# A change to a kernel

A Trainium2 kernel in raw Bass. Each change is traced through the code before it is run; then its result is given, and at the end why.

## The inputs

From the reference program:

~~~python
kernel_name = 'mk_decoder_postln_d1_seqx_r4_b8bfa3'
~~~

The reference program's inputs, by name, type and shape:

~~~text
x: float32 [4, 512, 256]
ctx_1024: float32 [4, 512, 256]
L0_attn_w_q: float32 [256, 256]
L0_attn_w_k: float32 [256, 256]
L0_attn_w_v: float32 [256, 256]
L0_attn_w_o: float32 [256, 256]
L0_xattn_w_sim: float32 [768]
L0_xattn_b_sim: float32 [1]
L0_xattn_W_qv: float32 [1024, 256]
L0_xattn_b_qv: float32 [256]
L0_ffn_router_w: float32 [160, 256]
L0_ffn_expert_bias: float32 [160]
L0_ffn_w_gate: float32 [160, 128, 256]
L0_ffn_w_down: float32 [160, 256, 128]
L0_ffn_w_gate_shared: float32 [128, 256]
L0_ffn_w_down_shared: float32 [256, 128]
~~~

## The kernel

This version passes the check below. Parts that the changes do not touch are left out, as marked.

~~~python
from contextlib import ExitStack
import concourse.bass as bass
from concourse import mybir
F32 = mybir.dt.float32
F32R = mybir.dt.float32r
BF16 = mybir.dt.bfloat16
I32 = mybir.dt.int32
U32 = mybir.dt.uint32
ALU = mybir.AluOpType
ACT = mybir.ActivationFunctionType
AX = mybir.AxisListType.X
P = 128
B, S, D = 4, 512, 256
DC = D // P
TT = S // P
HEADS, DH = 16, 16
HG = 4
NG = HEADS // HG
STEPS = B * NG
EXPERTS, TOP_K, INTER = 160, 8, 128
TOKENS = B * S
ROUTED_SCALE = 2.5
UNIT = 2 * P
UNITS = TOKENS * TOP_K // (P + 1) + 1
LATER = EXPERTS * P
POOL_ROWS = LATER + UNITS * UNIT
FILLS = 32
FILL_ROWS = POOL_ROWS // (FILLS * P)
assert FILLS * FILL_ROWS * P == POOL_ROWS
CODES = D + TOP_K
NAMES = CODES + TOP_K
ROW = NAMES + TOP_K
FAR = float(1 << 17)
BIG = float(1 << 20)
FIELD = 1 << 16
FIRST, MORE = 5, 2
ENTRIES = FIRST + MORE
SLOTS = FIRST + 2 * MORE
LISTED = 8
HALVES = 2
RING_E = HALVES * ENTRIES
PAGES_E = HALVES * SLOTS
BODIES = 32
KIND = (0, 1, None, 2, 3, None, 4)
PLACE_OF = (0, 1, FIRST, 2, 3, FIRST + 2, 4)
COLUMN = (0, 1, FIRST, 2, 3, FIRST + 1, 4)
LN_EPS = 1e-5
RING = 4
HALF = P // 2
def repeated(ap, at, count):
    shape = list(ap.shape)
    return ap.unsqueeze(at).broadcast_to(shape[:at] + [count] + shape[at:])
class At:
    def __init__(self, i, k, ring):
        self.i, self.k, self.ring = i, k, ring
        self.n = i * ring + k
        self.slot = k % ring
        self.fixed = isinstance(i, int)
    def back(self, by):
        return At(self.i, self.k - by, self.ring)
    def group(self, count):
        return self.i * (self.ring // count) + self.k // count
    def uses(self):
        return self.i + (self.k // self.ring + 1)
    def within(self, count):
        return not self.fixed or 0 <= self.n < count
    def first(self, count=1):
        return self.fixed and self.n < count
class Past(At):
    def __init__(self, i, k, ring):
        super().__init__(i, k, ring)
        self.fixed = False
    def within(self, count):
        return self.k < self.ring
    def back(self, by):
        return Past(self.i, self.k - by, self.ring)
def run_steps(eng, step, ring, first, rounds, last):
    for n in range(first):
        step(At(0, n, ring))
    with eng.Fori(0, rounds) as i:
        for k in range(first, first + ring):
            step(At(i, k, ring))
    for n in range(first + rounds * ring, last):
        step(At(0, n, ring))
def attend(nc, xt, wq, wk, wv, ident_d, Q, K, qd, kd, od, fill, pool, pool_filled, prefetch):
    NE = TT * HG
# ... lines 87 to 92 stand in the diff
        sem = lambda n: ctx.enter_context(nc.semaphore(n))
        V = sb("a_v", [P, B, TT, HEADS * 2 * DH])
        mx = sb("a_mx", [P, RING, TT, P])
        ident = sb("a_ident", [P, P])
        E = sb("a_e", [P, NE, S])
        hi = sb("a_hi", [P, NP, S], F32R)
        xT = E[:, 0:B * DC].rearrange("p (b c) s -> p b c s", b=B)
        Wq, Wk, Wv = (E[:, B * DC + n].rearrange("p (c d) -> p c d", c=DC) for n in range(3))
        lo = E[:, NE - NP:NE].bitcast(F32R)
        O, On, inv = sb("a_o", [P, S]), sb("a_on", [P, TT, HG, DH]), sb("a_inv", [P, TT, HG])
        psS = ctx.enter_context(nc.psum_tensor("a_psS", [P, 2, 2, S], F32))
        psT = ctx.enter_context(nc.psum_tensor("a_psT", [P, NT, S], F32))
        psO = ctx.enter_context(nc.psum_tensor("a_psO", [P, S], F32))
        const_in = sem("a_const_in")
        x_in = [sem(f"a_x_in{b}") for b in range(B)]
        w_in = [sem(f"a_w_in_{n}") for n in "qkv"]
        v_ones, mx_zero, fill_zero, shift_zero, shift_one = (
            sem(f"a_{n}") for n in ("v_ones", "mx_zero", "fill_zero", "shift_zero", "shift_one"))
        qk_made, v_made, hi_done, lo_done, v_done = (
            sem(f"a_{n}") for n in ("qk_made", "v_made", "hi_done", "lo_done", "v_done"))
        part_stored = [sem(f"a_part_stored{n}") for n in range(NP)]
        group_in = [sem(f"a_group_in{r}") for r in range(RING)]
        scored, maxed, turned, shifted0, shifted1 = (
            sem(f"a_{n}") for n in ("scored", "maxed", "turned", "shifted0", "shifted1"))
        rescored, expd, weighed = sem("a_rescored"), sem("a_expd"), sem("a_weighed")
        o_copied, o_turned, divided, stored = sem("a_o_copied"), sem("a_o_turned"), sem("a_divided"), sem("a_stored")
        inverted = sem("a_inverted")
        LOADS = 10
        LAST = STEPS + 3
        run = lambda eng, step: run_steps(eng, step, RING, RING, (STEPS - RING) // RING - 1, LAST)
        block = ctx.enter_context(nc.Block())
        @block.sync
        def _(sp):
            sp.dma_start(Wq, wq).then_inc(w_in[0], 16)
            sp.dma_start(xT[:, 0], xt[0]).then_inc(x_in[0], 16)
            sp.dma_start(Wk, wk).then_inc(w_in[1], 16)
            sp.dma_start(Wv, wv).then_inc(w_in[2], 16)
            for b in range(1, B):
                sp.dma_start(xT[:, b], xt[b]).then_inc(x_in[b], 16)
            sp.dma_start(ident[:], ident_d).then_inc(const_in, 16)
            def store_parts(b):
                for n in range(NP):
                    to = (qd, kd)[n // 2][2 * b + n % 2].rearrange("s e h g q -> s (e h g) q")
                    for part, (src, done) in enumerate(((hi, hi_done), (lo, lo_done))):
                        sp.wait_ge(done, NP * b + n + 1)
                        sp.dma_start(to[part], src[:, n].bitcast(F32)).then_inc(part_stored[n], 16)
            def load(at):
                if at.fixed and at.n % NG == 0 and at.n < RING + 1:
                    for n in range(NP):
                        sp.wait_ge(part_stored[n], 16 * 2 * (1 if at.n == 0 else B))
                if not at.first(RING):
                    sp.wait_ge(rescored, NE * (at.n - (RING - 1)))
                rows = lambda a, s0, s1, u: a[bass.ds(at.group(2), 1), s0:s1, :, u::2, at.k % 2].rearrange(
                    "a s e h q -> (a s e) h q")
                here = group_in[at.slot]
                for u in range(2):
                    at0 = HALF * u
                    Qf, Kf = Q[:, at.slot, u::2].bitcast(F32), K[:, at.slot, u::2].bitcast(F32)
                    sp.dma_start(Qf[at0:at0 + 2 * DH], rows(qd, 0, 2, u)).then_inc(here, 16)
                    sp.dma_start(Qf[at0 + 2 * DH:at0 + 3 * DH], rows(qd, 1, 2, u)).then_inc(here, 16)
                    sp.dma_start(Qf[at0 + 3 * DH:at0 + 4 * DH], rows(qd, 0, 1, u)).then_inc(here, 16)
                    sp.dma_start(Kf[at0:at0 + 2 * DH], rows(kd, 0, 2, u)).then_inc(here, 16)
                    sp.dma_start(Kf[at0 + 2 * DH:at0 + 4 * DH], rows(kd, 0, 2, u)).then_inc(here, 16)
            for b in range(B):
                store_parts(b)
                if b == 1:
                    load(At(0, 0, RING))
            def step(at):
                if at.back(-1).within(STEPS):
                    load(at.back(-1))
                if at.back(3).within(STEPS):
                    sp.wait_ge(divided, at.n - 2)
                    g = at.back(3)
                    cols = slice(g.slot * HG * DH, (g.slot + 1) * HG * DH)
                    sp.dma_start(od[bass.ds(g.uses() - 1, 1), :, :, cols].rearrange("a p t e -> (a p) t e"),
                                 On[:].rearrange("p t h e -> p t (h e)")).then_inc(stored, 16)
                if at.first():
                    sp.wait_ge(fill_zero, 1)
                if at.within(STEPS):
                    for i in range(FILLS // STEPS):
                        row = (at.n * (FILLS // STEPS) + i) * (FILL_ROWS * P)
                        sp.dma_start(pool[bass.ds(row, FILL_ROWS * P)].rearrange("(p k) r -> p (k r)", p=P),
                                     fill[:]).then_inc(pool_filled, 16)
                if at.fixed and at.n == STEPS:
                    prefetch(sp)
            run(sp, step)
            sp.wait_ge(stored, 16 * STEPS)
        @block.gpsimd
        def _(pool_eng):
            ones = V[:].rearrange("p b t (h e) -> p (b t h) e", e=2 * DH)[:, :, DH:]
            nc.gpsimd.memset(ones, 1.0).then_inc(v_ones, 1)
            nc.gpsimd.memset(fill[:], 0.0).then_inc(fill_zero, 1)
            nc.gpsimd.memset(mx[:], 0.0).then_inc(mx_zero, 1)
            pool_eng.wait_ge(v_ones, 1)
            pool_eng.wait_ge(fill_zero, 1)
            pool_eng.wait_ge(mx_zero, 1)
            for hh in range(HG):
                row = HALF * (1 - hh % 2) + 2 * DH * (hh // 2)
                nc.gpsimd.memset(K[main(1 - hh % 2), :, hh].bitcast(F32), 0.0).then_inc(shift_zero, 1)
                pool_eng.wait_ge(shift_zero, hh + 1)
                nc.gpsimd.memset(K[row:row + 1, :, hh].bitcast(F32), 1.0).then_inc(shift_one, 1)
                pool_eng.wait_ge(shift_one, hh + 1)
        @block.tensor
        def _(pe):
            def project(b):
                pe.wait_ge(x_in[b], 16)
                for n, (W, j) in enumerate(((Wq, 0), (Wq, 1), (Wk, 0), (Wk, 1))):
                    pe.wait_ge(w_in[n // 2], 16)
                    if b >= 1:
                        pe.wait_ge(lo_done, NP * (b - 1) + n + 1)
                    for c in range(DC):
                        last = nc.tensor.matmul(psS[:, n // 2, n % 2], W[:, c, j * P:(j + 1) * P], xT[:, b, c],
                                                start=c == 0, stop=c == DC - 1)
                    last.then_inc(qk_made, 1)
                pe.wait_ge(w_in[2], 16)
                for t in range(TT):
                    i = b * TT + t
                    if i >= NT:
                        pe.wait_ge(v_done, i - NT + 1)
                    for c in range(DC):
                        last = nc.tensor.matmul(psT[:, i % NT, 0:D], xT[:, b, c, t * P:(t + 1) * P], Wv[:, c],
                                                start=c == 0, stop=c == DC - 1)
                    last.then_inc(v_made, 1)
            def score(at, i):
                qt, pair = divmod(i, 2)
                if at.first() and i < 2:
                    pe.wait_ge(lo_done, NP * (B - 1) + 2 * (i + 1))
                else:
                    pe.wait_ge(maxed, at.n * TILE_PAIRS + (i - 1))
                for u in range(2):
                    hh = 2 * pair + u
                    last = nc.tensor.matmul(psS[:, pair, 1 - u], Q[main(u), at.slot, hh, qt * P:(qt + 1) * P],
                                            K[main(u), at.slot, hh], start=True, stop=True)
                last.then_inc(scored, 1)
            def turn_maxima(at):
# ... lines 228 to 259 stand in the diff
                    last = nc.tensor.matmul(psO[rows], V[:, at.n // NG, kt, head * 2 * DH:(head + 1) * 2 * DH],
# ... lines 261 to 269 stand in the diff
                scoring, turning, finishing, ending = (a.within(STEPS) for a in (at, m, f, g))
                if finishing:
                    pe.wait_ge(shifted0, f.n + 1)
# ... lines 273 to 295 stand in the diff
            for n in range(LAST):
                step(At(0, n, RING))
        @block.scalar
        def _(act):
            def split(b):
                for n in range(NP):
                    if b >= 1:
                        act.wait_ge(part_stored[n], 16 * 2 * b)
                    act.wait_ge(qk_made, NP * b + n + 1)
                    nc.scalar.activation(hi[:, n], psS[:, n // 2, n % 2], ACT.Copy).then_inc(hi_done, 1)
                for t in range(TT):
                    act.wait_ge(v_made, TT * b + t + 1)
                    if b == 0 and t == 0:
                        act.wait_ge(v_ones, 1)
                    nc.scalar.activation(V[:, b, t].rearrange("p (h e) -> p h e", h=HEADS)[:, :, 0:DH],
                                         psT[:, (b * TT + t) % NT, 0:D].rearrange("p (h e) -> p h e", h=HEADS),
# ... lines 312 to 318 stand in the diff
                if not at.first():
                    act.wait_ge(o_turned, at.n)
                nc.scalar.activation(O[:], psO[:], ACT.Copy).then_inc(o_copied, 1)
            def step(at):
                m, f, g = at.back(1), at.back(2), at.back(3)
                turning, finishing, ending = (a.within(STEPS) for a in (m, f, g))
                if finishing and f.first():
                    for n in range(NP):
                        act.wait_ge(part_stored[n], 16 * 2 * B)
                for i in range(NE):
                    if finishing:
# ... lines 330 to 339 stand in the diff
            run(act, step)
        @block.vector
        def _(dve):
            def split(b):
                for n in range(NP):
                    if b >= 1:
                        dve.wait_ge(part_stored[n], 16 * 2 * b)
                    dve.wait_ge(hi_done, NP * b + n + 1)
                    nc.vector.tensor_tensor(lo[:, n], psS[:, n // 2, n % 2], hi[:, n].bitcast(F32),
                                            ALU.subtract).then_inc(lo_done, 1)
            def divide(at):
# ... lines 351 to 363 stand in the diff
                    if at.within(STEPS):
                        qt, pair = divmod(i, 2)
                        dve.wait_ge(scored, at.n * TILE_PAIRS + (i + 1))
                        if at.first() and i == 0:
# ... lines 368 to 377 stand in the diff
        return range(const_in.num, inverted.num + 1)
class Order:
    def __init__(self, eng, sem):
        self.eng, self.sem, self.n = eng, sem, 0
    def do(self, ins):
        self.n += 1
        ins.then_inc(self.sem, 1)
    def sync(self, but=0):
        self.eng.wait_ge(self.sem, self.n - but)
    def hold(self):
        self.sync()
        self.n += 1
        self.eng.sem_inc(self.sem, 1)
MAGIC = float(0x5F3759DF)
def statistics(nc, o, h, st, mv, v, y, shift, t, ready):
    y, shift = y[:, 0:TT], shift[:, 0:TT]
    for i in range(TT):
        ready(i)
        o.do(nc.vector.bn_stats(st[:, i], h[:, i]))
    o.hold()
    for i in range(TT):
        o.do(nc.vector.bn_aggr(mv[:, i], st[:, i]))
    o.sync()
    o.do(nc.vector.tensor_scalar(v[:, 0], mv[:, :, 1], LN_EPS, None, ALU.add))
    o.sync()
    o.do(nc.vector.tensor_scalar(y.bitcast(I32), v[:, 0].bitcast(I32), 1, None, ALU.arith_shift_right))
    o.do(nc.vector.tensor_scalar(v[:, 1], v[:, 0], -0.5, None, ALU.mult))
    o.sync()
    o.do(nc.vector.tensor_scalar(y.bitcast(I32), y.bitcast(I32), -1.0, MAGIC, ALU.mult, ALU.add))
    o.sync()
    for _ in range(3):
        o.do(nc.vector.tensor_tensor(t, y, y, ALU.mult))
        o.sync()
        o.do(nc.vector.tensor_tensor(t, t, v[:, 1], ALU.mult))
        o.sync()
        o.do(nc.vector.scalar_tensor_tensor(y, t, 1.5, y, ALU.add, ALU.mult))
        o.sync()
    o.do(nc.vector.scalar_tensor_tensor(shift, mv[:, :, 0], -1.0, y, ALU.mult, ALU.mult))
    o.sync()
def normalize(nc, out, h, y, shift, done):
    for i in range(TT):
        nc.scalar.activation(out[:, i], h[:, i], ACT.Identity, scale=y[:, i:i + 1],
                             bias=shift[:, i:i + 1]).then_inc(done, 1)
CONSTS = {"ident": P, "below": P, "far": EXPERTS, "home": EXPERTS, "expert": EXPERTS, "field": EXPERTS, "entry": 3, "slot": TOP_K * TT}
COL = {}
for _name, _n in CONSTS.items():
    COL[_name] = slice(sum(CONSTS[k] for k in COL), sum(CONSTS[k] for k in COL) + _n)
N_CONST = sum(CONSTS.values())
class MixInputs:
    def __init__(self, nc, ctx, consts, wo, wqv, wr, w, cols, rowsb, x, ctx_t, ctx_r):
        sb = lambda n, s: ctx.enter_context(nc.sbuf_tensor(n, s, F32))
        self.C, self.Wo, self.Wqv = sb("m_c", [P, N_CONST]), sb("m_wo", [P, DC, D]), sb("m_wqv", [P, 4 * DC, D])
        self.Wr = sb("m_wr", [P, DC, EXPERTS])
        self.Ws = sb("m_ws", [P, DC * INTER + D])
        self.Cols = sb("m_cols", [P, DC * 2 + 1])
        self.Rb = sb("m_rowsb", [P, 2 * D + EXPERTS])
        self.X, self.CT, self.CR = sb("m_x", [P, TT, D]), sb("m_ct", [P, DC, S]), sb("m_cr", [P, TT, D])
        self.const_in, self.weights_in, self.x_in, self.ct_in, self.cr_in = (
            ctx.enter_context(nc.semaphore(f"m_{n}")) for n in ("const_in", "weights_in", "x_in", "ct_in", "cr_in"))
        self.sources = consts, wo, wqv, wr, w, cols, rowsb, x, ctx_t, ctx_r
    def load(self, sp):
        consts, wo, wqv, wr, w, cols, rowsb, x, ctx_t, ctx_r = self.sources
        for dst, src in ((self.C, consts), (self.Wo, wo), (self.Cols, cols), (self.Rb, rowsb)):
            sp.dma_start(dst[:], src).then_inc(self.const_in, 16)
        sp.dma_start(self.X[:], x[0]).then_inc(self.x_in, 16)
        sp.dma_start(self.CT[:], ctx_t[0]).then_inc(self.ct_in, 16)
        sp.dma_start(self.CR[:], ctx_r[0]).then_inc(self.cr_in, 16)
        for dst, src in ((self.Wqv, wqv), (self.Wr, wr), (self.Ws, w[EXPERTS])):
            sp.dma_start(dst[:], src).then_inc(self.weights_in, 16)
def mix(nc, inputs, x, ctx_t, ctx_r, od, rows, place, dispatch, last_sent, tables, w, pool_filled, x2d, spent):
    with ExitStack() as ctx:
        sb = lambda n, s, d=F32: ctx.enter_context(nc.sbuf_tensor(n, s, d))
        sem = lambda n: ctx.enter_context(nc.semaphore(n))
        C, Wo, Wqv, Wr, Ws, Cols, Rb = (
            inputs.C, inputs.Wo, inputs.Wqv, inputs.Wr, inputs.Ws, inputs.Cols, inputs.Rb)
        X, CT, CR = inputs.X, inputs.CT, inputs.CR
        const_in, weights_in, x_in, ct_in, cr_in = (
            inputs.const_in, inputs.weights_in, inputs.x_in, inputs.ct_in, inputs.cr_in)
        ones, below = sb("m_ones", [P, P], BF16), sb("m_below", [P, P], BF16)
        ones32, ones_row = sb("m_ones32", [P, P]), sb("m_ones160", [P, EXPERTS])
        O = sb("m_o", [P, TT, D])
# ... lines 459 to 465 left out
        y, shift = sb("m_y", [P, 2 * TT]), sb("m_shift", [P, 2 * TT])
# ... lines 467 to 484 left out
        within, chosen_row = step1, step2
# ... lines 486 to 494 left out
        ident = C[:, COL["ident"]]
# ... lines 496 to 516 left out
        def _(sp):
            def load_o(b):
                sp.dma_start(O[:], od[b]).then_inc(o_in, 16)
# ... lines 520 to 542 left out
            for h in range(HALVES):
                listed = tables.half(h)
# ... lines 545 to 563 left out
        def _(pe):
# ... lines 565 to 567 left out
            def turn(src, bank, done, ready=None, at=0):
                for t in range(TT):
                    if ready is not None:
                        pe.wait_ge(ready, at + (t + 1))
                    for c in range(DC):
                        last = nc.tensor.transpose(ps[:, bank + c, t * P:(t + 1) * P],
                                                   src[:, t, c * P:(c + 1) * P], ident)
                last.then_inc(done, 1)
            def turn_heads(b):
                pe.wait_ge(o_in, b * 16 + 16)
                turn(O, 0, o_turned)
            def project_heads(b):
# ... lines 580 to 582 left out
                for t in range(TT):
                    nc.tensor.matmul(h[:, t], ident, X[:, t], start=True, stop=False)
# ... lines 585 to 611 left out
            def step(n, part_b, part_c, part_a):
# ... lines 613 to 632 left out
                def turn_row(i):
# ... lines 634 to 636 left out
                    for j in range(TT):
                        last = nc.tensor.transpose(ps[:, 6 + i % 2, j * P:(j + 1) * P],
                                                   A[:, i, j * P:(j + 1) * P], ident)
# ... lines 640 to 651 left out
                nc.tensor.transpose(ps[0:1, 4, 0:P], um[:], ident).then_inc(um_turned, 1)
# ... lines 653 to 679 left out
                for t in range(TT):
                    if t == 1 and part_a:
                        turn_heads(n + 1)
                    nc.tensor.matmul(h[:, t], ident, X1b[:, t], start=True, stop=False)
# ... lines 684 to 709 left out
        def _(act):
            act.wait_ge(const_in, 16 * 4)
            nc.scalar.activation(below[:], C[:, COL["below"]], ACT.Copy).then_inc(below_set, 1)
            w2, w3 = Cols[:, 0:DC], Cols[:, DC:2 * DC]
            def copy_heads(b):
                act.wait_ge(o_turned, b + 1)
                for c in range(DC):
                    last = nc.scalar.activation(OT[:, c], ps[:, c], ACT.Copy)
                last.then_inc(ot_done, 1)
            def copy_x1(b):
                act.wait_ge(x1_turned, b + 1)
                for c in range(DC):
                    nc.scalar.activation(ET[:, c], ps[:, c], ACT.Identity, scale=w3[:, c:c + 1], bias=w2[:, c:c + 1])
                    last = nc.scalar.activation(X1T[:, c], ps[:, c], ACT.Copy)
                last.then_inc(x1t_done, 1)
            def start(b):
                copy_heads(b)
                act.wait_ge(measured, b + 1)
                normalize(nc, X1, two(2), y, shift, normed)
                copy_x1(b)
            def step(n, part_b, part_c, part_a):
                tile = lambda t: n * TT + (t + 1)
                if part_b:
                    def exp_row(i):
                        act.wait_ge(row_maxed, tile(i))
                        nc.scalar.activation(A[:, i], ps[:, 4 + i % 2], ACT.Exp, bias=nmax[:, i:i + 1],
                                             accum_out=rsum[:, i:i + 1]).then_inc(row_expd, 1)
                    def scale_row(i):
                        act.wait_ge(row_inverted, tile(i))
                        nc.scalar.activation(A[:, i], A[:, i], ACT.Copy, scale=rinv[:, i:i + 1]).then_inc(row_scaled, 1)
                    def copy_row(i):
                        act.wait_ge(row_turned, tile(i))
                        nc.scalar.activation(AT[:, :, i * P:(i + 1) * P],
                                             ps[:, 6 + i % 2].rearrange("p (j q) -> p j q", j=TT),
                                             ACT.Copy).then_inc(at_done, 1)
# ... lines 745 to 754 left out
                    nc.scalar.activation(eb[:], u[:], ACT.Exp, bias=ng[:]).then_inc(eb_done, 1)
                if part_b:
                    for c in range(DC):
                        act.wait_ge(hq_made, DC * n + (c + 1))
                        nc.scalar.activation(HQ[:, c], ps[:, c], ACT.Copy).then_inc(hq_done, 1)
# ... lines 760 to 766 left out
                normalize(nc, rows[:, n % 2, :, 0:D], two(4), y[:, TT:], shift[:, TT:], normed2)
                act.wait_ge(x2_turned, n + 1)
                for c in range(DC):
                    last = nc.scalar.activation(X2T[:, c], ps[:, 6 + c], ACT.Copy)
                last.then_inc(x2t_done, 1)
                if part_a:
                    act.wait_ge(measured, n + 2)
                    normalize(nc, X1, two(2), y, shift, normed)
# ... lines 775 to 782 left out
        def _(dve):
            dve.wait_ge(const_in, 16 * 4)
            dve.wait_ge(ones_set, 3)
            nc.vector.tensor_copy(slots[:], C[:, COL["slot"]].rearrange("p (t k) -> p t k", t=TT)).then_inc(state_set, 1)
# ... lines 787 to 797 left out
            def measure_heads(b):
                statistics(nc, o1, two(2), st, mv, v, y, shift, t4[:], lambda t: dve.wait_ge(projected, b * TT + ((t | 1) + 1)))
                dve.sem_inc(measured, 1)
            def use_x1(b):
                dve.wait_ge(normed, TT * (b + 1))
                o1.do(nc.vector.tensor_tensor(X1b[:], X1[:], repeated(bqv, 1, TT), ALU.add))
                for t in range(TT):
                    o1.do(nc.vector.tensor_tensor_reduce(out=junk1[:], in0=X1[:, t], in1=w1b, scale=1.0, scalar=0.0,
# ... lines 806 to 810 left out
            def step(n, part_b, part_c, part_a):
# ... lines 812 to 816 left out
                def logits():
                    dve.wait_ge(routed, n + 1)
                    for t in range(0, TT, 2):
                        last = nc.vector.tensor_tensor(lg[:, t:t + 2], two(4)[:, t:t + 2, 0:EXPERTS],
                                                       repeated(ebias, 1, 2), ALU.add)
# ... lines 822 to 848 left out
                def pack():
                    dve.wait_ge(mask_done, n)
                    do(nc.vector.tensor_tensor(chosen[:], pr[:], mask[:], ALU.mult))
                    do(nc.vector.tensor_tensor(field[:], repeated(C[:, COL["field"]], 1, TT), mask[:], ALU.mult))
# ... lines 853 to 859 left out
                def unpack():
# ... lines 861 to 874 left out
                    do(nc.vector.tensor_tensor(rows[:, u_, :, D:CODES], prob8[:].bitcast(F32), repeated(winv[:], 2, TOP_K),
                                               ALU.mult))
                    sync()
                def count_rows():
                    dve.wait_ge(ranked, n)
                    for t in range(0, TT, 2):
                        ts = slice(t, t + 2)
                        do(nc.vector.tensor_tensor(rank[:, ts], before[:, ts, 0:EXPERTS], repeated(count[:], 1, 2), ALU.add))
# ... lines 883 to 885 left out
                def grow():
# ... lines 887 to 897 left out
                    first = 0.0 if b == 0 else ends[:, b - 1, EXPERTS - 1:]
                    do(nc.vector.tensor_tensor_scan(ends[:, b], ones_row[:], grown[:], first, ALU.mult, ALU.add))
# ... lines 900 to 905 left out
                    do(nc.vector.scalar_tensor_tensor(step1[:], rank[:], float(P), repeated(shift1[:], 1, TT), ALU.is_ge, ALU.mult))
                    do(nc.vector.tensor_tensor(step2[:], rank[:], repeated(limit[:], 1, TT), ALU.is_ge))
                    sync()
                    do(nc.vector.tensor_tensor(step2[:], step2[:], repeated(shift2[:], 1, TT), ALU.mult))
# ... lines 910 to 920 left out
                    do(nc.vector.tensor_tensor(key[:], repeated(C[:, COL["far"]], 1, TT), rank[:], ALU.subtract))
# ... lines 922 to 932 left out
                def list_entries():
# ... lines 934 to 937 left out
                    do(nc.vector.tensor_scalar(within[:], starts[:], at[:, 2:3], None, ALU.is_le))
                    sync()
                    do(nc.vector.scalar_tensor_tensor(within[:], ends[:], at[:, 2:3], within[:], ALU.is_le, ALU.subtract))
# ... lines 941 to 945 left out
                    do(nc.vector.scalar_tensor_tensor(chosen_row[:], within[:], -1.0, repeated(C[:, COL["expert"]], 1, TT),
                                                      ALU.mult, ALU.mult, accum_out=listed[:, 2:3]))
                    sync()
                    for i in range(3):
                        do(nc.vector.tensor_scalar(spread[:, i], ident, listed[:, i:i + 1], None, ALU.mult))
# ... lines 951 to 1040 left out
                if part_b:
                    statistics(nc, o1, two(4), st, mv, v, y[:, TT:], shift[:, TT:], t4[:],
# ... lines 1043 to 1055 left out
class Tables:
    def __init__(self, nc, ctx):
        self.nc = nc
        sb = lambda n, s, d: ctx.enter_context(nc.sbuf_tensor(n, s, d))
# ... lines 1060 to 1064 left out
    def half(self, h):
        return self.nc.values_load_multi_w_load_instructions(
            self.entry[0:1, bass.ds(h, 1)].rearrange("a h e -> a (h e)"), engines=[mybir.EngineType.SP], min_val=0,
            max_val=EXPERTS, skip_runtime_bounds_check_because="every entry is an expert's number or the shared expert's")[1]
    def load_weights(self, sp, w, slot, e):
        return sp.dma_start(self.W[:, slot], w[bass.ds(e, 1)].rearrange("a p n -> (a p) n")).then_inc(self.w_in[slot], 16)
def experts(nc, tokens, tables, last_sent, w, pool, contrib):
    ORDERED = 5
    pages_of = [1 if KIND[j] is not None else 2 for j in range(ENTRIES)]
    pages_before = [sum(pages_of[:j]) for j in range(ENTRIES)]
    at_half = lambda at: at.i * HALVES + at.k // ENTRIES
    at_entry = lambda at: at.slot % ENTRIES
    pages = lambda at: pages_of[at_entry(at)]
    page = lambda at: at.slot // ENTRIES * SLOTS + PLACE_OF[at_entry(at)]
    pages_done = lambda at: at.i * PAGES_E + at.k // ENTRIES * SLOTS + pages_before[at_entry(at)]
    half = lambda at: at.slot // ENTRIES
    ALL = BODIES * RING_E
    with ExitStack() as ctx:
        sb = lambda n, s, d=F32: ctx.enter_context(nc.sbuf_tensor(n, s, d))
        sem = lambda n: ctx.enter_context(nc.semaphore(n))
        ident, ident_in = tokens.ident, tokens.ident_in
        W, w_in = tables.W, tables.w_in
        X, Y = sb("e_x", [P, PAGES_E, ROW]), sb("e_y", [P, PAGES_E, D])
        weight, dest = sb("e_weight", [P, PAGES_E]), sb("e_dest", [P, PAGES_E], U32)
        same, chosen_w, chosen_d = (sb(f"e_{n}", [P, SLOTS, TOP_K]) for n in ("same", "chosen_w", "chosen_d"))
        slot = sb("e_slot", [P, SLOTS])
# ... lines 1091 to 1110 left out
        def _(sp):
            sp.dma_start(ident[:], tokens.ident_d).then_inc(ident_in, 16)
            listed = {}
            def load_rows(at, e):
                n, j = pages(at), COLUMN[at_entry(at)]
                row = e * P if j < FIRST else LATER + (at_half(at) * MORE + (j - FIRST)) * UNIT
                sp.dma_start(X[:, page(at):page(at) + n],
                             pool[bass.ds(row, n * P)].rearrange("(p k) r -> p k r", k=n)).then_inc(x_in[at.slot], 16)
            def step(at):
                h, j = half(at), at_entry(at)
                if j == 0:
                    listed[h] = tables.half(at_half(at))
                v = listed[h][COLUMN[j]]
                if at.first(RING_E):
# ... lines 1125 to 1135 left out
                tables.load_weights(sp, w, at.slot, v)
# ... lines 1137 to 1139 left out
        def _(pe):
            pe.wait_ge(ident_in, 16)
            def step(at):
                if at.within(ALL):
                    pe.wait_ge(x_in[at.slot], 16 * at.uses())
                    if not at.first(2):
                        pe.wait_ge(xt_done, at.n - 1)
                    n = pages(at)
                    for c in range(DC):
                        for k in range(n):
                            last = nc.tensor.transpose(psX[:, at.k % 2, (c * n + k) * P:(c * n + k + 1) * P],
                                                       X[:, page(at) + k, c * P:(c + 1) * P], ident[:])
                    last.then_inc(turned, 1)
                f = at.back(1)
                if f.within(ALL):
                    pe.wait_ge(w_in[f.slot], 16 * f.uses())
                    pe.wait_ge(xt_done, at.n)
                    if not f.first(2):
                        pe.wait_ge(silu_done, at.n - 2)
                    n = pages(f) * P
                    for c in range(DC):
                        last = nc.tensor.matmul(psG[:, f.k % 2, 0:n], W[:, f.slot, c * INTER:(c + 1) * INTER],
                                                XT[:, f.k % 2, c * n:(c + 1) * n], start=c == 0, stop=c == DC - 1)
                    last.then_inc(gated, 1)
                f = at.back(2)
                if f.within(ALL):
                    pe.wait_ge(silu_done, at.n - 1)
                    if not f.first(2):
                        pe.wait_ge(y_done, pages_done(at.back(3)))
                    for k in range(pages(f)):
                        last = nc.tensor.matmul(psY[:, f.k % 2, k * D:(k + 1) * D], G[:, f.k % 2, k * P:(k + 1) * P],
                                                W[:, f.slot, DC * INTER:], start=True, stop=True)
# ... lines 1172 to 1174 left out
        def _(dve):
            def pick(at, part):
                h, hn = half(at), at_half(at)
                slots = slice(h * SLOTS, (h + 1) * SLOTS)
                if part == 0:
                    for r in range(h * ENTRIES, (h + 1) * ENTRIES):
                        dve.wait_ge(x_in[r], 16 * at.uses())
                    nc.vector.tensor_tensor(same[:], X[:, slots, NAMES:ROW].bitcast(I32),
                                            repeated(tables.expert[:, bass.ds(hn, 1)].rearrange("p h s -> p (h s)"), 2, TOP_K),
# ... lines 1184 to 1189 left out
                if part == 2:
                    dve.wait_ge(picking, hn * ORDERED + 3)
                    if not at.first(RING_E):
                        dve.wait_ge(sent[h], 16 * SLOTS * (at.uses() - 1))
                    nc.vector.tensor_reduce(weight[:, slots], chosen_w[:], AX, ALU.add).then_inc(picking, 1)
                    nc.vector.tensor_reduce(slot[:], chosen_d[:], AX, ALU.add).then_inc(picking, 1)
                    dve.wait_ge(picking, hn * ORDERED + 5)
                    nc.vector.tensor_scalar(dest[:, slots], slot[:], BIG, None, ALU.add).then_inc(picked, 1)
            def step(at):
                dve.wait_ge(turned, at.n + 1)
                if not at.first(2):
# ... lines 1201 to 1207 left out
        def _(act):
            def step(at):
                f = at.back(1)
                if f.within(ALL):
                    act.wait_ge(gated, at.n)
                    if not f.first(2):
# ... lines 1214 to 1216 left out
                f = at.back(2)
                if f.within(ALL):
# ... lines 1219 to 1221 left out
                    for k in range(pages(f)):
                        nc.scalar.activation(Y[:, page(f) + k], psY[:, f.k % 2, k * D:(k + 1) * D], ACT.Copy,
                                             scale=weight[:, page(f) + k:page(f) + k + 1]).then_inc(y_done, 1)
            run(act, step, 2)
        @block.gpsimd
        def _(pool_eng):
            def step(at):
                f = at.back(2)
                if f.within(ALL):
                    for k in range(pages(f)):
                        pool_eng.wait_ge(y_done, pages_done(f) + (k + 1))
                        pool_eng.sem_inc(sending, 1)
                        nc.gpsimd.indirect_dma_start(
# ... lines 1235 to 1237 left out
                            oob_is_err=False).then_inc(sent[half(f)], 16)
# ... lines 1239 to 1241 left out
class Tokens:
    def __init__(self, nc, ctx, ident_d, x2d):
        self.ident = ctx.enter_context(nc.sbuf_tensor("c_ident", [P, P], F32))
        self.X = ctx.enter_context(nc.sbuf_tensor("c_x", [P, B, TT, D], F32))
        self.ident_in = ctx.enter_context(nc.semaphore("c_ident_in"))
        self.x_in = [ctx.enter_context(nc.semaphore(f"c_x_in{b}")) for b in range(B)]
# ... lines 1248 to 1251 left out
def combine(nc, tokens, contrib, out):
    RING = 2
    with ExitStack() as ctx:
        sb = lambda n, s, d=F32: ctx.enter_context(nc.sbuf_tensor(n, s, d))
        sem = lambda n: ctx.enter_context(nc.semaphore(n))
        Cn = sb("c_c", [P, RING, TT, TOP_K, D])
        X, ident, ident_in, x_in = tokens.X, tokens.ident, tokens.ident_in, tokens.x_in
        H, Y = sb("c_h", [P, RING, TT, D]), sb("c_y", [P, RING, TT, D])
        st, mv, v = sb("c_st", [P, TT, 6]), sb("c_mv", [P, TT, 2]), sb("c_v", [P, 2, TT])
        y, shift, t4 = sb("c_rstd", [P, RING, TT]), sb("c_shift", [P, RING, TT]), sb("c_t4", [P, TT])
# ... lines 1262 to 1279 left out
        def _(pe):
            pe.wait_ge(ident_in, 16)
            for b in range(B):
                r = b % RING
                pe.wait_ge(x_in[b], 16)
                for t in range(TT):
# ... lines 1286 to 1288 left out
                    nc.tensor.matmul(bank, ident[:], X[:, b, t], start=True, stop=False)
                    pe.wait_ge(c_in[r * TT + t], 16 * (b // RING + 1))
                    for k in range(TOP_K // 2):
                        last = nc.tensor.matmul(bank, ident[:], Cn[:, r, t, k], start=False, stop=k == TOP_K // 2 - 1)
                    last.then_inc(summed, 1)
        @block.scalar
        def _(act):
            for b in range(B):
# ... lines 1297 to 1300 left out
                normalize(nc, Y[:, r], H[:, r], y[:, r], shift[:, r], normed)
# ... lines 1302 to 1306 left out
        def _(dve):
            o = Order(dve, ordered)
            for b in range(B):
# ... lines 1310 to 1319 left out
                statistics(nc, o, H[:, r], st, mv, v, y[:, r], shift[:, r], t4[:],
                           lambda t: dve.wait_ge(added, TT * b + t + 1))
                dve.sem_inc(measured, 1)
def decoder_layer(nc, xt, x, ctx_t, ctx_r, wq, wk, wv, wo, wqv, wr, cols, rowsb, w, consts, out):
    dram = lambda n, s, d=F32: nc.dram_tensor(n, s, d, kind="Internal").ap()
    qd, kd = (dram(n, [STEPS // 2, 2, DH, HG, 2, S]) for n in ("q_parts", "k_parts"))
# ... lines 1326 to 1328 left out
    with ExitStack() as ctx:
        pool_filled = ctx.enter_context(nc.semaphore("pool_filled"))
        inputs = MixInputs(nc, ctx, consts, wo, wqv, wr, w, cols, rowsb, x, ctx_t, ctx_r)
        with ExitStack() as heads:
            Q, K = (heads.enter_context(nc.sbuf_tensor(n, [P, RING, HG, S], F32R)) for n in ("a_q", "a_k"))
            fill = heads.enter_context(nc.sbuf_tensor("fill", [P, FILL_ROWS * ROW], F32))
            spent = attend(nc, xt, wq, wk, wv, consts[:, COL["ident"]], Q, K, qd, kd, od, fill, pool, pool_filled,
# ... lines 1336 to 1348 left out
        tokens = Tokens(nc, ctx, consts[:, COL["ident"]], x2d)
        experts(nc, tokens, tables, last_sent, w, pool, contrib)
        combine(nc, tokens, contrib, out)
def constants(np):
    c = np.zeros((P, N_CONST), np.float32)
    p = np.arange(P)
    c[:, COL["ident"]] = np.eye(P)
# ... lines 1356 to 1363 left out
    c[:, COL["slot"]] = ((p[:, None, None] + P * t[:, None]) * TOP_K + k - BIG).reshape(P, -1)
    return {"consts": c}
def kernel(**inputs):
# ... lines 1367 to 1373 left out
    by_step = lambda a: chunked(a.T.reshape(D, DC, 2, HG, DH).transpose(0, 1, 4, 3, 2).reshape(D, D))
# ... lines 1375 to 1398 left out
~~~

## The check

Each version is built for the chip and then run in the instruction-level simulator with its race detector on. The run must end, and the outputs must be finite and agree with the reference within bounds. A version can fail by a data race, a semaphore race, a deadlock, NaN or inf, wrong values, a read of memory that it has not written, or a refusal by the build. The simulator fills memory that was never written with NaN and refuses most reads of bytes that still belong to an earlier tile.

## Change 1, to the kernel above

~~~diff
--- before.py
+++ after.py
@@ -87,6 +87,9 @@
     NT = 3
     TILE_PAIRS = TT * HG // 2
     NP = 4
+    TURNED = 1
+    BANK = [(k + (k >= 4) + (k >= 6)) % NT for k in range(NE)]
+    BEFORE = [None] * 3 + [0, 2, 3, 4, 5, None, 6, 7, 8, 9, 10, 11, 12]
     main = lambda u: slice(HALF * u, HALF * (u + 1))
     with ExitStack() as ctx:
         sb = lambda n, s, d=F32: ctx.enter_context(nc.sbuf_tensor(n, s, d))
@@ -228,32 +231,33 @@
                 pe.wait_ge(maxed, TILE_PAIRS * (at.n + 1))
                 if at.first():
                     pe.wait_ge(mx_zero, 1)
+                    pe.wait_ge(v_done, B * TT)
                 else:
-                    pe.wait_ge(shifted0, at.n)
-                    pe.wait_ge(shifted1, at.n)
-                if at.back(2).within(STEPS):
-                    pe.wait_ge(divided, at.n - 1)
+                    pe.wait_ge(expd, (at.n - 1) * NE + 2)
                 for qt in range(TT):
-                    last = nc.tensor.transpose(psO[:, qt * P:(qt + 1) * P], mx[:, at.slot, qt], ident[:])
+                    last = nc.tensor.transpose(psT[:, TURNED, qt * P:(qt + 1) * P], mx[:, at.slot, qt], ident[:])
                 last.then_inc(turned, 1)
-            def rescore(at, kt, half):
-                for i in (kt * HG + 2 * half, kt * HG + 2 * half + 1):
-                    if i >= NT:
-                        pe.wait_ge(expd, at.n * NE + (i - NT + 1))
-                    elif at.first():
-                        pe.wait_ge(v_done, B * TT - (NT - 1 - i))
-                    elif i == 0:
-                        pe.wait_ge(expd, at.n * NE)
-                    nc.tensor.matmul(psT[:, i % NT], K[:, at.slot, i % HG, kt * P:(kt + 1) * P],
-                                     Q[:, at.slot, i % HG], start=True, stop=True).then_inc(rescored, 1)
+            def rescore(at, k):
+                m, g = at.back(-1), at.back(1)
+                if k < NT:
+                    if at.first():
+                        pe.wait_ge(v_done, B * TT)
+                    else:
+                        pe.wait_ge(expd, at.n * NE - (NT - 1 - k))
+                elif BEFORE[k] is not None:
+                    pe.wait_ge(expd, at.n * NE + BEFORE[k] + 1)
+                elif g.within(STEPS):
+                    pe.wait_ge(divided, g.n + 1)
+                else:
+                    pe.wait_ge(shifted0, m.n + 1)
+                    pe.wait_ge(shifted1, m.n + 1)
+                kt, hh = divmod(k, HG)
+                nc.tensor.matmul(psT[:, BANK[k]], K[:, at.slot, hh, kt * P:(kt + 1) * P],
+                                 Q[:, at.slot, hh], start=True, stop=True).then_inc(rescored, 1)
             def weigh(at, kt):
                 pe.wait_ge(expd, at.n * NE + HG * (kt + 1))
-                if kt == 0:
-                    if not at.first():
-                        pe.wait_ge(divided, at.n)
-                    if at.back(-1).within(STEPS):
-                        pe.wait_ge(shifted0, at.n + 2)
-                        pe.wait_ge(shifted1, at.n + 2)
+                if kt == 0 and not at.first():
+                    pe.wait_ge(o_copied, at.n)
                 for hh in range(HG):
                     rows = slice(2 * DH * hh, 2 * DH * (hh + 1))
                     head = at.n % NG * HG + hh
@@ -261,9 +265,15 @@
                                             E[:, kt * HG + hh], start=kt == 0, stop=kt == TT - 1)
                 last.then_inc(weighed, 1)
             def turn_values(at):
+                m, f = at.back(-2), at.back(-1)
                 pe.wait_ge(o_copied, at.n + 1)
+                if m.within(STEPS):
+                    pe.wait_ge(shifted0, m.n + 1)
+                    pe.wait_ge(shifted1, m.n + 1)
+                elif f.within(STEPS):
+                    pe.wait_ge(expd, f.n * NE + 2)
                 for t in range(TT):
-                    last = nc.tensor.transpose(psO[:, t * P:(t + 1) * P], O[:, t * P:(t + 1) * P], ident[:])
+                    last = nc.tensor.transpose(psT[:, TURNED, t * P:(t + 1) * P], O[:, t * P:(t + 1) * P], ident[:])
                 last.then_inc(o_turned, 1)
             def step(at):
                 m, f, g = at.back(1), at.back(2), at.back(3)
@@ -273,23 +283,22 @@
                     pe.wait_ge(shifted1, f.n + 1)
                     if f.first():
                         pe.wait_ge(shift_one, HG)
-                    rescore(f, 0, 0)
-                    rescore(f, 0, 1)
-                if ending:
-                    weigh(g, TT - 1)
                 if scoring:
                     pe.wait_ge(group_in[at.slot], 16 * LOADS * at.uses())
                 for i in range(TILE_PAIRS):
-                    if finishing and i < TILE_PAIRS - 2:
-                        rescore(f, i // 2 + 1, i % 2)
+                    if finishing:
+                        rescore(f, 2 * i)
+                        rescore(f, 2 * i + 1)
+                    if turning and i == 1:
+                        turn_maxima(m)
                     if scoring:
                         score(at, i)
-                    if ending and i == 1:
+                    if ending and i == 0:
+                        weigh(g, TT - 1)
+                    if ending and i == 2:
                         turn_values(g)
-                    if turning and i == 3:
-                        turn_maxima(m)
-                    if finishing and i >= TILE_PAIRS - TT + 1:
-                        weigh(f, i - (TILE_PAIRS - TT + 1))
+                    if finishing and i in (3, 5, 7):
+                        weigh(f, (i - 3) // 2)
             for b in range(B):
                 project(b)
             pe.wait_ge(const_in, 16)
@@ -312,7 +321,7 @@
                                          ACT.Copy).then_inc(v_done, 1)
             def shift(at):
                 act.wait_ge(turned, at.n + 1)
-                nc.scalar.activation(Q[main(1), at.slot, 0::2], repeated(psO[main(1)], 1, 2), ACT.Copy,
+                nc.scalar.activation(Q[main(1), at.slot, 0::2], repeated(psT[main(1), TURNED], 1, 2), ACT.Copy,
                                      scale=-1.0).then_inc(shifted0, 1)
             def copy_values(at):
                 act.wait_ge(weighed, TT * (at.n + 1))
@@ -330,10 +339,10 @@
                         act.wait_ge(rescored, f.n * NE + (i + 1))
                         if not f.first() and i % HG == 0:
                             act.wait_ge(weighed, f.n * TT - (TT - 1 - i // HG))
-                        nc.scalar.activation(E[:, i], psT[:, i % NT], ACT.Exp, scale=DH ** -0.5).then_inc(expd, 1)
-                    if ending and i == HG:
+                        nc.scalar.activation(E[:, i], psT[:, BANK[i]], ACT.Exp, scale=DH ** -0.5).then_inc(expd, 1)
+                    if ending and i == 1:
                         copy_values(g)
-                    if turning and i == NE * 5 // 8:
+                    if turning and i == 3:
                         shift(m)
             for b in range(B):
                 split(b)
@@ -351,13 +360,13 @@
                 dve.wait_ge(o_turned, at.n + 1)
                 if not at.first():
                     dve.wait_ge(stored, 16 * at.n)
-                o = psO[:].rearrange("p (t h e) -> p t h e", t=TT, h=HG)
+                o = psT[:, TURNED].rearrange("p (t h e) -> p t h e", t=TT, h=HG)
                 nc.vector.reciprocal(inv[:], o[:, :, :, DH]).then_inc(inverted, 1)
                 dve.wait_ge(inverted, at.n + 1)
                 nc.vector.tensor_tensor(On[:], o[:, :, :, 0:DH], repeated(inv[:], 3, DH), ALU.mult).then_inc(divided, 1)
             def shift(at):
                 dve.wait_ge(turned, at.n + 1)
-                nc.vector.tensor_scalar(Q[main(0), at.slot, 1::2], repeated(psO[main(0)], 1, 2), -1.0, None,
+                nc.vector.tensor_scalar(Q[main(0), at.slot, 1::2], repeated(psT[main(0), TURNED], 1, 2), -1.0, None,
                                         ALU.mult).then_inc(shifted1, 1)
             def step(at):
                 for i in range(TILE_PAIRS):
@@ -368,10 +377,10 @@
                             dve.wait_ge(mx_zero, 1)
                         nc.vector.tensor_reduce(mx[:, at.slot, qt, 2 * DH * pair::HALF], psS[:, pair], AX,
                                                 ALU.max).then_inc(maxed, 1)
-                    if at.back(3).within(STEPS) and i == 1:
+                    if at.back(1).within(STEPS) and i == 0:
+                        shift(at.back(1))
+                    if at.back(3).within(STEPS) and i == 2:
                         divide(at.back(3))
-                    if at.back(1).within(STEPS) and i == 4:
-                        shift(at.back(1))
             for b in range(B):
                 split(b)
             run(dve, step)
~~~

### Trace

1. Hunks in order.
   - New `TURNED = 1`, table `BANK`, table `BEFORE`.
   - `turn_maxima` now writes psT bank 1 instead of psO, with waits on v_done or expd.
   - `rescore(at, k)` handles one tile and takes bank and wait from the tables.
   - `weigh` at kt 0 waits o_copied only, besides its expd wait.
   - `turn_values` writes psT bank 1, with waits on shifted0/shifted1 or expd.
   - The PE step has a new interleaving.
   - ACT: `shift` reads psT, exp reads `BANK[i]`, copy_values at i == 1, shift at i == 3.
   - DVE: `divide` and `shift` read psT; shift at i == 0, divide at i == 2.

2. Tables. NE = 16, NT = 3. BANK for k = 0..15 is 0,1,2,0,2,0,2,0,1,2,0,1,2,0,1,2. BEFORE has 3 + 13 = 16 entries. The previous user of each bank is: k=3←0, 4←2, 5←3, 6←4, 7←5, 9←6, 10←7, 11←8, 12←9, 13←10, 14←11, 15←12. Every entry matches. k=8 is None, and its bank 1 was last a tile at k=1. Between k=1 and k=8 bank 1 is lent to the transposes.

3. Crossing to the next step. For k < 3 the wait is `at.n * NE - (NT - 1 - k)`. k=0 needs exp 13 of the previous step (count 14 of it), k=1 needs exp 14, k=2 needs exp 15. The last users of banks 0, 1, 2 are exactly 13, 14, 15. For f = 0, v_done ≥ 16 covers every projection read.

4. PE order in step n, with m = n-1, f = n-2, g = n-3.
   - i=0: R0 R1, score 0, weigh(g,3).
   - i=1: R2 R3, turn_maxima(m), score 1.
   - i=2: R4 R5, score 2, turn_values(g).
   - i=3: R6 R7, score 3, weigh(f,0).
   - i=4: R8 R9, score 4.
   - weigh(f,1) comes at i=5 and weigh(f,2) at i=7.

5. Can turn_maxima(m) overwrite bank 1 while exp 1 of f reads it? It waits expd ≥ (m.n-1)*16 + 2, and m.n-1 is f.n, so exp 1 is finished. For m = 0, in step 1, there is no f; the old content is a V projection, covered by v_done ≥ 16. In step 2, R1 of f = 0 overwrites the transposed maxima of m = 0. The retained waits shifted0 ≥ 1 and shifted1 ≥ 1 ahead of the loop cover both readers.

6. turn_values(g) into bank 1. Inside it `m = at.back(-2)` is n-1 and `f = at.back(-1)` is n-2. Steps 3..16 wait for both shifts of m. Step 17 has m = 16 outside, so expd ≥ 15*16+2 covers exp 1. Step 18 takes neither branch; bank 1 was last tile 14 of f = 15. weigh(15,3), issued earlier, waits expd ≥ 256, and o_copied ≥ 16 stands behind it, so that reader is finished too.

7. R8 into bank 1. `g = at.back(1)` relative to f is n-3, and divided ≥ g.n+1 covers both DVE reads, since the multiply that increments divided follows the reciprocal and its inverted wait. In step 2, f = 0 gives g = -1, outside because PE uses fixed At objects only. The else branch waits shifted0 ≥ 2 and shifted1 ≥ 2, the readers of m = 1. In step 17, g = 14 is within, so divided ≥ 15.

8. psO now belongs to weigh alone. weigh(f,0) starts a new group; the previous sum finished with weigh(g,3) at i=0 of this step. o_copied ≥ f.n means copy_values(g) has read it. Does any start=True clear an open sum? The four heads write partitions 32*hh, one quadrant each, and the Trainium skill's PSUM page puts the clear at bank × written quadrant. Formerly transposes used this bank; now nothing does between weigh(f,0) and weigh(f,3). The groups stay whole.

9. E. weigh(f,kt) waits expd ≥ 16f + 4(kt+1). The overwrite by exp i waits weighed ≥ 4f - (3 - i//4). For i=0 that is weigh(g,0), issued in step n-1; for i=12, weigh(g,3), issued at i=0. Both precede the exp without needing it.

10. Deadlock, ACT against PE. ACT runs exp 0, exp 1, copy_values(g), exp 2, exp 3, shift(m), exp 4 onward. copy_values needs weighed ≥ 4(g+1), supplied at PE i=0, after R0, R1 and score 0. Behind the waits ahead of the loop, these need only exp 13 and 14 of the previous step and maxed ≥ 8n-1. R3 needs exp 0, turn_maxima exp 1, R4 exp 2, R5 exp 3. ACT shift(m) needs turned, already issued at PE i=1. turn_values needs shifted0, after exp 3, whose tile R3 is issued. R6 and R7 need exp 4 and 5, whose tiles R4 and R5 precede. No loop closes here.

11. Deadlock, DVE against PE. DVE runs reduce 0, shift(m), reduce 1, reduce 2, divide(g). Shift needs turn_maxima, which needs maxed ≥ 8(m+1), from the previous DVE step. Score 2 needs maxed ≥ 8n+1, reduce 0; score 3 needs reduce 1, after a shift already satisfiable. divide needs turn_values, which needs shifted1, given after reduce 0, and stored ≥ 16g, a DMA whose SP wait is divided of the prior step. R8 then needs divide, which sits behind reduce 2 and score 2, issued before turn_values. This is free as well. In step 16 scoring is off and only the shift and divide remain; in step 18 only divide(15).

12. SP. group_in for n is now waited for before any rescore of step n. load(n) is issued in SP step n-1 and waits rescored ≥ 16(n-3), meaning tiles of step index n-4 and lower, rescored at PE step n-2. The slot's old Q and K had their last readers there. SP's previous wait, divided ≥ n-4, is also complete by PE step n-2. Moving the group_in wait forward costs no cycle.

13. Simultaneous readers of bank 1. ACT shift takes `psT[main(1), TURNED]`, partitions 64–127; DVE shift takes 0–63. The Trainium skill says different quadrants of one bank do not collide. DVE divide reads all partitions after turn_values, hence after the ACT shift; the next ACT read of bank 1 is exp 8, behind divided. Other ACT exps in that interval use banks 2 and 0.

14. O and Q writes. turn_values reads O after o_copied; the next copy waits o_turned. Shift writes Q halves that score(m) does not read, and the slot's former rescore(m-4) lies ahead of turned in PE order, where matmuls complete in program order. Rescore(f) waits for both shifts of f before step work.

15. Shapes. `psT[main(1), TURNED]` is [64, 512], as psO's slice was, and repeated makes [64, 2, 512]. `psT[:, TURNED]` splits 4*4*32 = 512. Transposes are fp32 into fp32. PSUM stays 4 + 3 + 1 = 8 banks. The loops on ACT and DVE use static i for BANK, so the dynamic body indexes properly.

16. Weighing. No unordered access, cycle or changed value was found. The riskiest new access is R8 overwriting bank 1 after two transposes had it; `pe.wait_ge(divided, g.n + 1)`, with the shifted waits for f = 0, closes it. The forecast is a pass, the residual doubt being the hidden lines.

Verdict before the run: it passes the check (chance of passing: 92 in 100).

### Result

The version passed the check. It also gave the right result on a Trainium2 chip.

## Why change 1 passed

A near version deadlocked:

~~~text
DeadlockException: Deadlock detected!
simulate(): machine quiescent with 60 timeline(s) still parked — deadlock:
  core 0 I-180: parked on SemWait { wait: SyncWait { sync_type: semaphore, id: 137, ant_name: Some("a_rescored"), wait_mode: sem_ge_imm, wait_value: Some(16), wait_reg: None }, receive_overhead_ns: 0 }
  core 0 I-2238: parked on SemWait { wait: SyncWait { sync_type: semaphore, id: 137, ant_name: Some("a_rescored"), wait_mode: sem_ge_imm, wait_value: Some(9), wait_reg: None }, receive_overhead_ns: 8 }
[cut]
~~~

From that version to this one:

~~~diff
--- before.py
+++ after.py
@@ -378,8 +378,8 @@
                         nc.vector.tensor_reduce(mx[:, at.slot, qt, 2 * DH * pair::HALF], psS[:, pair], AX,
                                                 ALU.max).then_inc(maxed, 1)
-                    if at.back(3).within(STEPS) and i == 1:
+                    if at.back(1).within(STEPS) and i == 0:
+                        shift(at.back(1))
+                    if at.back(3).within(STEPS) and i == 2:
                         divide(at.back(3))
-                    if at.back(1).within(STEPS) and i == 4:
-                        shift(at.back(1))
             for b in range(B):
                 split(b)
~~~

Nothing printed breaks. The tightest place is bank 1 of psT, lent to the transposes between tile 1 and tile 8. `rescore(f, 8)` is the `None` entry of `BEFORE`: it waits `divided` for g or, in step 2 where g is -1, `shifted0` and `shifted1` for m = 1, both ≥ 2. PE meets it at i = 4, ahead of `score(at, 4)`. So no DVE shift or divide that it needs may sit behind a reduction that needs score 4 or later.

Here DVE does the shift after reduction 0 and the divide after reduction 2. Scores 0 to 2 are issued at i = 0 to 2, so both can run.

In the near version the shift stood at i == 4, after a reduction that waits `scored` ≥ 2*8 + 5 = 21. Score 4 is behind tile 8, tile 8 waits `shifted1` ≥ 2, and the shift waits for score 4: a cycle. The message fits. One wait on `a_rescored` is for 9, which is likely ACT's exp 8 of f = 0. The wait for 16 is likely SP's `load` for n = 4. Only tiles 0 to 7 had been made. The deciding rule comes from the code: each queue is in order, and a wait must not depend on work behind it.

The trace in hindsight. The forecast was right. Step 11 decided it: DVE's order of reduction 0, shift, reduction 2, divide was run against PE's scores, and tile 8 was followed to the divide. Step 7 had the step 2 case, where `shifted1` ≥ 2 is the wait that the near version could not meet. No step that bears on the result is false; step 15 slips in naming DVE as a user of `BANK`, which only PE and ACT index, while DVE reads psT through `TURNED`. The pass agrees with the closing of the doubt about left-out lines, as far as the check goes.

To carry over. When a PSUM bank is lent to another use between two tiles, find the wait that takes it back and check that the last reader's place in its own queue needs nothing the waiting engine issues later. Test the first trip, where the wait takes another branch.
